# A change to a kernel

A Trainium2 kernel in Tile for eight cores. Each change is traced through the code before it is run; then its result is given, and at the end why.

## The inputs

From the reference program:

~~~python
kernel_name = 'mk_seq_postln_d1_jaxref_r4_942cfd'
~~~

The reference program's inputs, by name, type and shape, before any split over the cores:

~~~text
L0_attn_x: bfloat16 [4, 2048, 256]
L0_attn_sin: bfloat16 [1369, 16]
L0_attn_cos: bfloat16 [1369, 16]
L0_attn_w_qkv: bfloat16 [256, 768]
L0_attn_b_qkv: bfloat16 [768]
L0_attn_w_proj: bfloat16 [256, 256]
L0_attn_b_proj: bfloat16 [256]
L0_ffn_w_gate: bfloat16 [704, 256]
L0_ffn_w_up: bfloat16 [704, 256]
L0_ffn_w_down: bfloat16 [256, 704]
~~~

## The kernel

This version passes the check below. Lines that stand in the diff are not repeated here, as marked.

~~~python
import concourse.bass as bass
import concourse.tile as tile
from concourse import mybir
from concourse.masks import make_identity
F32 = mybir.dt.float32
BF16 = mybir.dt.bfloat16
I32 = mybir.dt.int32
ALU = mybir.AluOpType
ACTF = mybir.ActivationFunctionType
AX = mybir.AxisListType
N_TOK, C, H, DH = 2048, 256, 16, 16
N_ROPE = 1369
PREFIX = N_TOK - N_ROPE
OWN = N_TOK // 2
INTER = 704
GROUP = [list(range(8))]
ALL = ("core_a", "core_b", "hbm")
def input_shard_spec():
    return {
        "L0_attn_x": (("core_a", "core_b"), None, None),
        "L0_ffn_w_gate": (ALL, None),
        "L0_ffn_w_up": (ALL, None),
        "L0_ffn_w_down": (ALL, None),
    }
def kernel(tc, ins, outs):
    nc = tc.nc
    x = ins["L0_attn_x"]
    cos, sin = ins["L0_attn_cos"], ins["L0_attn_sin"]
    w_qkv, b_qkv = ins["L0_attn_w_qkv"], ins["L0_attn_b_qkv"]
    w_proj, b_proj = ins["L0_attn_w_proj"], ins["L0_attn_b_proj"]
    w_gate, w_up, w_down = ins["L0_ffn_w_gate"], ins["L0_ffn_w_up"], ins["L0_ffn_w_down"]
    out = outs[0]
    V, S, G, T, SY = nc.vector, nc.scalar, nc.gpsimd, nc.tensor, nc.sync
    from contextlib import ExitStack
    with ExitStack() as es:
        pool = lambda **k: es.enter_context(tc.tile_pool(**k))
        cst = pool(name="cst", bufs=1)
        dram = pool(name="dram", bufs=1, space=bass.MemoryType.DRAM)
        wk = pool(name="wk", bufs=2)
        pP = pool(name="pP", bufs=12)
        psS = es.enter_context(tc.psum_pool(name="psS", bufs=3))
        psO = es.enter_context(tc.psum_pool(name="psO", bufs=1))
# ... lines 43 to 223 stand in the diff
                    T.transpose(ps[:, (i * 2 + c) * 88 : (i * 2 + c + 1) * 88], gq[:, i, c * 128 : c * 128 + 128], ident[0:88, 0:88])
            for c in range(6):
                T.transpose(ps[:, 352 + c * 32 : 384 + c * 32], dq[:, c * 128 : c * 128 + 128], ident[0:32, 0:32])
# ... lines 227 to 245 stand in the diff
                for gi in range(2):
                    r = 32 * (2 * pr + gi)
                    kt = kt0 + k
                    T.matmul(
                        s[:, gi, k * Q : (k + 1) * Q],
# ... lines 251 to 285 stand in the diff
            V.reciprocal(rc[:], ps[:, :, :, 16])
            V.tensor_tensor(
# ... lines 288 to 311 stand in the diff
                    every_o[:].rearrange("p r t c -> p r (t c)"), obs[ci][:].rearrange("p t c -> p (t c)"),
# ... lines 313 to 409 stand in the diff
~~~

## The check

Each version is built for the chip and then run in the instruction-level simulator with its race detector on. The run must end, and the outputs must be finite and agree with the reference within bounds. A version can fail by a data race, a semaphore race, a deadlock, NaN or inf, wrong values, a read of memory that it has not written, or a refusal by the build. The simulator fills memory that was never written with NaN and refuses most reads of bytes that still belong to an earlier tile. Tile gives a tile its slot at its first write; tiles of one tag take their slots in the order in which the code first writes them, while other ready work may be reordered; a deadlock over slots is found when the kernel is built.

## Change 1, to the kernel above

~~~diff
--- before.py
+++ after.py
@@ -43,181 +43,182 @@
         psM = es.enter_context(tc.psum_pool(name="psM", bufs=1))
         pid = SY.partition_id()
         half = pid % 2
-        off_own = half * OWN
-        off_oth = (1 - half) * OWN
-        fill = cst.tile([97, 2, 112], BF16, name="fill")
-        V.memset(fill[:, 0], 1.0)
-        V.memset(fill[:, 1], 0.0)
-        cosP = dram.tile([N_TOK, DH], BF16, name="cosP")
-        sinP = dram.tile([N_TOK, DH], BF16, name="sinP")
-        for i, (tab, src) in enumerate(((cosP, cos), (sinP, sin))):
+        vpid = V.partition_id()
+        vhalf = vpid % 2
+        csn = cst.tile([128, 2, 16, DH], BF16, name="csn")
+        V.memset(csn[:, 0], 1.0)
+        V.memset(csn[:, 1], 0.0)
+        p0, j0 = PREFIX // 16, PREFIX % 16
+        for i, src in ((0, cos), (1, sin)):
             S.dma_start(
-                out=tab[0:PREFIX, :].flatten().rearrange("(p f) -> p f", p=97),
-                in_=fill[:, i],
+                out=csn[p0 + 1 : 128, i],
+                in_=src[16 - j0 : N_ROPE, :].rearrange("(p j) d -> p j d", j=16),
             )
-            S.dma_start(out=tab[PREFIX:N_TOK, :], in_=src[:, :])
+            S.dma_start(out=csn[p0 : p0 + 1, i, j0:16, :], in_=src[0 : 16 - j0, :].unsqueeze(0))
         xn = cst.tile([128, 16, C], BF16, name="xn")
-        for hf, off in ((0, off_own), (1, off_oth)):
-            for q in range(2):
-                SY.dma_start(
-                    out=xn[:, hf * 8 + q * 4 : hf * 8 + q * 4 + 4, :],
-                    in_=x[0, bass.ds(off, OWN), :].rearrange("(p j) c -> p j c", p=128)[
-                        :, q * 4 : q * 4 + 4, :
-                    ],
-                )
+        xv = x[0, :, :].rearrange("(p j) c -> p j c", j=16)
         wqkv = cst.tile([128, 2, 3 * C], BF16, name="wqkv")
-        S.dma_start(out=wqkv[:], in_=w_qkv[:, :].rearrange("(c p) n -> p c n", p=128))
+        wv_ = w_qkv[:, :].rearrange("(c p) n -> p c n", p=128)
+        for q in range(4):
+            hf = half if q < 2 else (1 - half)
+            SY.dma_start(
+                out=xn[:, q * 4 : q * 4 + 4, :],
+                in_=xv[:, bass.ds(hf * 8 + (q % 2) * 4, 4), :],
+            )
+            if q == 0:
+                S.dma_start(out=wqkv[:, :, 0 : 2 * C], in_=wv_[:, :, 0 : 2 * C])
         bqkv = cst.tile([1, 3 * C], BF16, name="bqkv")
         S.dma_start(out=bqkv[:], in_=b_qkv[:].unsqueeze(0))
-        csn = cst.tile([128, 2, 16, DH], BF16, name="csn")
-        for i, tab in ((0, cosP), (1, sinP)):
-            for hf, off in ((0, off_own), (1, off_oth)):
-                SY.dma_start(
-                    out=csn[:, i, hf * 8 : hf * 8 + 8, :],
-                    in_=tab[bass.ds(off, OWN), :].rearrange("(p j) d -> p j d", p=128),
-                )
+        S.dma_start(out=wqkv[:, :, 2 * C : 3 * C], in_=wv_[:, :, 2 * C : 3 * C])
         bv_bc = cst.tile([128, C], BF16, name="bv_bc")
-        G.dma_start(out=bv_bc[:], in_=b_qkv[2 * C : 3 * C].partition_broadcast(128))
+        SY.dma_start(out=bv_bc[:], in_=b_qkv[2 * C : 3 * C].partition_broadcast(128))
         bp_bc = cst.tile([128, C], BF16, name="bp_bc")
-        G.dma_start(out=bp_bc[:], in_=b_proj[:].partition_broadcast(128))
+        SY.dma_start(out=bp_bc[:], in_=b_proj[:].partition_broadcast(128))
         wp = cst.tile([128, 2, C], BF16, name="wp")
-        G.dma_start(out=wp[:], in_=w_proj[:, :].rearrange("(c p) n -> p c n", p=128))
+        SY.dma_start(out=wp[:], in_=w_proj[:, :].rearrange("(c p) n -> p c n", p=128))
         wgu = cst.tile([88, 2, C], BF16, name="wgu")
-        G.dma_start(out=wgu[:, 0, :], in_=w_gate[:, :])
-        G.dma_start(out=wgu[:, 1, :], in_=w_up[:, :])
+        SY.dma_start(out=wgu[:, 0, :], in_=w_gate[:, :])
+        SY.dma_start(out=wgu[:, 1, :], in_=w_up[:, :])
         wd = cst.tile([32, INTER], BF16, name="wd")
-        G.dma_start(out=wd[:], in_=w_down[:, :])
+        SY.dma_start(out=wd[:], in_=w_down[:, :])
+        es.enter_context(tc.manual_schedule(engines={
+            mybir.EngineType.PE, mybir.EngineType.Activation, mybir.EngineType.DVE, mybir.EngineType.Pool}))
+        ident = cst.tile([128, 128], BF16, name="ident")
+        make_identity(nc, ident[:])
         identf = cst.tile([128, 128], F32, name="identf")
-        make_identity(nc, identf[:])
-        ident = cst.tile([128, 128], BF16, name="ident")
-        V.tensor_copy(ident[:], identf[:])
         one1 = cst.tile([1, 1], BF16, name="one1")
-        V.memset(one1[:], 1.0)
+        G.memset(one1[:], 1.0)
+        warm = cst.tile([1, 1], F32, name="warm")
+        S.activation(warm[:], one1[:], ACTF.Exp)
         mhalf = cst.tile([128, 8], F32, name="mhalf")
-        G.memset(mhalf[:], -0.5)
-        dup = cst.tile([128, 4, 2, DH], BF16, name="dup")
-        dsum = cst.tile([128, 4, DH], BF16, name="dsum")
-        idv = ident[:].rearrange("p (g e d) -> p g e d", g=4, e=2)
-        V.tensor_tensor(out=dsum[:], in0=idv[:, :, 0, :], in1=idv[:, :, 1, :], op=ALU.add)
-        for e in range(2):
-            V.tensor_copy(dup[:, :, e, :], dsum[:])
-        wQK, bias_row = [], cst.tile([1, 2, H, 32], BF16, name="bias_row")
-        for i in range(2):
-            w = cst.tile([128, 2, H, 32], BF16, name=f"wqk{i}")
-            src = wqkv[:, :, i * C : (i + 1) * C].rearrange("p c (h d) -> p c h d", d=DH)
-            bsrc = bqkv[:, i * C : (i + 1) * C].rearrange("p (h d) -> p h d", d=DH)
-            for c in range(2):
-                V.tensor_copy(w[:, c, :, 0:16], src[:, c])
-                V.tensor_scalar(out=w[:, c, :, 16:24], in0=src[:, c, :, 8:16], scalar1=-1.0, scalar2=None, op0=ALU.mult)
-                V.tensor_copy(w[:, c, :, 24:32], src[:, c, :, 0:8])
-            G.tensor_copy(bias_row[:, i, :, 0:16], bsrc)
-            G.tensor_scalar(out=bias_row[:, i, :, 16:24], in0=bsrc[:, :, 8:16], scalar1=-1.0, scalar2=0.0, op0=ALU.mult, op1=ALU.add)
-            G.tensor_copy(bias_row[:, i, :, 24:32], bsrc[:, :, 0:8])
-            wQK.append(w)
-        bqk = cst.tile([128, 8], F32, name="bqk")
-        bps = psM.tile([128, 8], F32, name="bps", tag="M")
-        for i in range(2):
-            for hg in range(4):
-                T.matmul(
-                    bps[:, i * 4 + hg : i * 4 + hg + 1],
-                    lhsT=bias_row[:, i, hg * 4 : hg * 4 + 4, :].rearrange("p h e -> p (h e)"),
-                    rhs=one1[:], start=True, stop=True,
-                )
-        V.tensor_copy(bqk[:], bps[:])
         xT = [cst.tile([128, 2, 512], BF16, name=f"xT{i}") for i in range(4)]
         Tt = [cst.tile([128, 512], BF16, name=f"Tt{i}") for i in range(4)]
         KT = [[cst.tile([128, 512], BF16, name=f"KT{h}_{i}") for i in range(4)] for h in range(4)]
         QT = [[cst.tile([128, 512], BF16, name=f"QT{h}_{i}") for i in range(2)] for h in range(4)]
-        vA = [cst.tile([128, H, 32], BF16, name=f"vA{i}") for i in range(16)]
-        tn = cst.tile([128, 16, 4, 2, DH], BF16, name="tn")
-        for kt in range(16):
-            G.memset(vA[kt][:, :, 16:32], 0.0)
-            G.memset(vA[kt][:, :, 16:17], 1.0)
-        def ps_tile(early, shape, dt, name):
-            if early:
+        vA = [cst.tile([128, 4, H, 32], BF16, name=f"vA{i}") for i in range(4)]
+        tn = [cst.tile([128, 4, 4, 2, DH], BF16, name=f"tn{i}") for i in range(4)]
+        bx = cst.tile([128, 8, C], F32, name="bx")
+        bias_row = cst.tile([1, 2, H, 32], BF16, name="bias_row")
+        wQK = [cst.tile([128, 2, H, 32], BF16, name=f"wqk{i}") for i in range(2)]
+        bqk = cst.tile([128, 8], F32, name="bqk")
+        def spread(eng, dst, src):
+            eng.tensor_copy(dst[..., 0:16], src)
+            eng.tensor_scalar(out=dst[..., 16:24], in0=src[..., 8:16], scalar1=-1.0, scalar2=0.0, op0=ALU.mult, op1=ALU.add)
+            eng.tensor_copy(dst[..., 24:32], src[..., 0:8])
+        for i in range(2):
+            b_ = bqkv[:, i * C : (i + 1) * C].rearrange("p (h d) -> p h d", d=DH)
+            d_ = bias_row[:, i]
+            G.tensor_copy(d_[:, :, 0:16], b_)
+            G.tensor_scalar(out=d_[:, :, 16:24], in0=b_[:, :, 8:16], scalar1=-1.0, scalar2=0.0, op0=ALU.mult, op1=ALU.add)
+            G.tensor_copy(d_[:, :, 24:32], b_[:, :, 0:8])
+        G.tensor_copy(identf[:], ident[:])
+        G.memset(mhalf[:], -0.5)
+        for k in range(4):
+            G.memset(vA[k][:, :, :, 16:32], 0.0)
+            G.memset(vA[k][:, :, :, 16:17], 1.0)
+        def w_prep(i):
+            for c in range(2):
+                src = wqkv[:, c, i * C : (i + 1) * C].rearrange("p (h d) -> p h d", d=DH)
+                d_ = wQK[i][:, c]
+                V.tensor_copy(d_[:, :, 0:16], src)
+                V.tensor_scalar(out=d_[:, :, 16:24], in0=src[:, :, 8:16], scalar1=-1.0, scalar2=None, op0=ALU.mult)
+                V.tensor_copy(d_[:, :, 24:32], src[:, :, 0:8])
+        dup = cst.tile([128, 4, 2, DH], BF16, name="dup")
+        idv = ident[:].rearrange("p (g e d) -> p g e d", g=4, e=2)
+        for e in range(2):
+            V.tensor_tensor(out=dup[:, :, e, :], in0=idv[:, :, 0, :], in1=idv[:, :, 1, :], op=ALU.add)
+        def psum(slot, shape, dt, name):
+            if slot == "S":
                 return psS.tile(shape, dt, name=name, tag="S")
             return psM.tile(shape, dt, name=name, tag="M")
-        def do_xT(pc):
-            ps = ps_tile(True, [128, 2, 4, 128], BF16, "xps")
+        def tn_build(pc):
+            hf = vhalf if pc < 2 else (1 - vhalf)
+            for i in range(2):
+                V.tensor_copy(
+                    tn[pc][:, :, :, i, :],
+                    csn[:, i, bass.ds(hf * 8 + (pc % 2) * 4, 4), :].unsqueeze(2).to_broadcast([128, 4, 4, DH]),
+                )
+        def do_T(pc, eng, slot="S"):
+            ps = psum(slot, [128, 4, 128], BF16, "tps")
+            for j in range(4):
+                T.transpose(ps[:, j, :], tn[pc][:, j].rearrange("p g i d -> p (g i d)"), ident[:])
+            f = S.copy if eng == "S" else V.tensor_copy
+            f(Tt[pc][:], ps[:].rearrange("p j t -> p (j t)"))
+        def do_xT(pc, eng, slot="S"):
+            ps = psum(slot, [128, 2, 4, 128], BF16, "xps")
             for j in range(4):
                 for c in range(2):
                     T.transpose(ps[:, c, j, :], xn[:, pc * 4 + j, c * 128 : c * 128 + 128], ident[:])
-            V.tensor_copy(xT[pc][:], ps[:].rearrange("p c j t -> p c (j t)"))
-        def do_T(pc):
-            for i in range(2):
-                V.tensor_copy(
-                    tn[:, pc * 4 : pc * 4 + 4, :, i, :],
-                    csn[:, i, pc * 4 : pc * 4 + 4, :].unsqueeze(2).to_broadcast([128, 4, 4, DH]),
-                )
-            ps = ps_tile(True, [128, 4, 128], BF16, "tps")
-            for j in range(4):
-                T.transpose(ps[:, j, :], tn[:, pc * 4 + j].rearrange("p g i d -> p (g i d)"), ident[:])
-            S.copy(Tt[pc][:], ps[:].rearrange("p j t -> p (j t)"))
-        def qk_mm(i, hg, pc, early):
-            ps = ps_tile(early, [128, 512], F32, "qkps")
+            f = S.copy if eng == "S" else V.tensor_copy
+            f(xT[pc][:], ps[:].rearrange("p c j t -> p c (j t)"))
+        def qk_mm(i, hg, pc, slot):
+            ps = psum(slot, [128, 512], F32, "qkps")
             for c in range(2):
                 T.matmul(
                     ps[:], lhsT=wQK[i][:, c, hg * 4 : hg * 4 + 4, :].rearrange("p h e -> p (h e)"),
                     rhs=xT[pc][:, c, :], start=(c == 0), stop=(c == 1),
                 )
             return ps
-        def do_Q(hg, pc, early=False):
-            ps = qk_mm(0, hg, pc, early)
+        def do_K(hg, pc, slot="M"):
+            ps = qk_mm(1, hg, pc, slot)
             V.scalar_tensor_tensor(
-                out=QT[hg][pc][:], in0=ps[:], scalar=bqk[:, hg : hg + 1], in1=Tt[pc][:], op0=ALU.add, op1=ALU.mult
+                out=KT[hg][pc][:], in0=ps[:], scalar=bqk[:, 4 + hg : 5 + hg], in1=Tt[pc][:], op0=ALU.add, op1=ALU.mult
             )
-        def do_K(hg, pc, early=False):
-            ps = qk_mm(1, hg, pc, early)
-            kk = wk.tile([128, 512], BF16, name="kk", tag="kk")
+        def gen_Q(hg, pc, slot="M", eng="V"):
+            ps = qk_mm(0, hg, pc, slot)
+            qq = wk.tile([128, 512], BF16, name="qq", tag="qq")
             V.scalar_tensor_tensor(
-                out=kk[:], in0=ps[:], scalar=bqk[:, 4 + hg : 5 + hg], in1=Tt[pc][:], op0=ALU.add, op1=ALU.mult
+                out=qq[:], in0=ps[:], scalar=bqk[:, hg : hg + 1], in1=Tt[pc][:], op0=ALU.add, op1=ALU.mult
             )
-            ps2 = ps_tile(early, [128, 512], F32, "kdps")
-            T.matmul(ps2[:], lhsT=dup[:].rearrange("p g e d -> p (g e d)"), rhs=kk[:], start=True, stop=True)
-            if early:
-                S.copy(KT[hg][pc][:], ps2[:])
-            else:
-                V.tensor_copy(KT[hg][pc][:], ps2[:])
-        def do_V(kt, early=False):
-            ps = ps_tile(early, [128, C], F32, "vps")
-            for c in range(2):
-                T.matmul(
-                    ps[:], lhsT=xT[kt // 4][:, c, (kt % 4) * 128 : (kt % 4) * 128 + 128],
-                    rhs=wqkv[:, c, 2 * C : 3 * C], start=(c == 0), stop=(c == 1),
-                )
+            yield
+            ps2 = psum(slot, [128, 512], F32, "qdps")
+            T.matmul(ps2[:], lhsT=dup[:].rearrange("p g e d -> p (g e d)"), rhs=qq[:], start=True, stop=True)
+            (S.copy if eng == "S" else V.tensor_copy)(QT[hg][pc][:], ps2[:])
+            yield
+        def do_V4(pc, slot="S"):
+            ps = psum(slot, [128, 4, C], F32, "vps")
+            for j in range(4):
+                for c in range(2):
+                    T.matmul(
+                        ps[:, j], lhsT=xT[pc][:, c, j * 128 : j * 128 + 128],
+                        rhs=wqkv[:, c, 2 * C : 3 * C], start=(c == 0), stop=(c == 1),
+                    )
             V.tensor_tensor(
-                out=vA[kt][:, :, 0:16], in0=ps[:].rearrange("p (h d) -> p h d", d=DH),
-                in1=bv_bc[:].rearrange("p (h d) -> p h d", d=DH), op=ALU.add,
+                out=vA[pc][:, :, :, 0:16], in0=ps[:].rearrange("p j (h d) -> p j h d", d=DH),
+                in1=bv_bc[:].rearrange("p (h d) -> p h d", d=DH).unsqueeze(1).to_broadcast([128, 4, H, DH]), op=ALU.add,
             )
-        def quant(src, dst, P, nb, tg, half_scale=False):
-            n = nb * 16
+        def gen_quant(src, dst, P, nb, tg, half_scale=False):
             am = wk.tile([P, nb], F32, name="am" + tg, tag="am" + tg)
             sc = wk.tile([P, nb], F32, name="sc" + tg, tag="sc" + tg)
             rc = wk.tile([P, nb], F32, name="rc" + tg, tag="rc" + tg)
             v = wk.tile([P, nb, 16], F32, name="v" + tg, tag="v" + tg)
             m = wk.tile([P, nb, 16], F32, name="m" + tg, tag="m" + tg)
+            bc = lambda t: t[:].unsqueeze(2).to_broadcast([P, nb, 16])
             V.tensor_reduce(out=am[:], in_=src, axis=AX.X, op=ALU.max, apply_absolute_value=True)
             V.tensor_scalar(out=sc[:], in0=am[:], scalar1=(1.0 / 6.0) * (1 + 4e-7), scalar2=1e-12, op0=ALU.mult, op1=ALU.max)
             V.reciprocal(rc[:], sc[:])
-            bc = lambda t: t[:].unsqueeze(2).to_broadcast([P, nb, 16])
+            yield
             V.tensor_tensor(out=v[:], in0=src, in1=bc(rc), op=ALU.mult)
             V.tensor_scalar(out=m[:].bitcast(I32), in0=v[:].bitcast(I32), scalar1=0x7F800000, scalar2=None, op0=ALU.bitwise_and)
+            yield
             V.tensor_scalar(out=m[:], in0=m[:], scalar1=1.0, scalar2=1.5 * 2.0**22, op0=ALU.max, op1=ALU.mult)
             V.tensor_tensor(out=v[:], in0=v[:], in1=m[:], op=ALU.add)
+            yield
             V.tensor_tensor(out=v[:], in0=v[:], in1=m[:], op=ALU.subtract)
             if half_scale:
                 V.tensor_scalar(out=sc[:], in0=sc[:], scalar1=0.5, scalar2=None, op0=ALU.mult)
             V.tensor_tensor(out=dst, in0=v[:], in1=bc(sc), op=ALU.mult)
+            yield
+        blk = lambda ap: ap.rearrange("p (b e) -> p b e", e=16)
         mine = cst.tile([128, 544], BF16, name="mine")
         every = cst.tile([128, 8, 544], BF16, name="every")
-        def do_weights():
+        def gen_weights():
             gq = cst.tile([88, 2, C], BF16, name="gq")
             dq = cst.tile([32, 768], BF16, name="dq")
             V.memset(dq[:, INTER:768], 0.0)
             for i in range(2):
-                quant(wgu[:, i, :].rearrange("p (b e) -> p b e", e=16), gq[:, i, :].rearrange("p (b e) -> p b e", e=16),
-                      88, 16, "w", half_scale=(i == 1))
-            quant(wd[:].rearrange("p (b e) -> p b e", e=16), dq[:, 0:INTER].rearrange("p (b e) -> p b e", e=16), 32, 44, "h")
+                yield from gen_quant(blk(wgu[:, i, :]), blk(gq[:, i, :]), 88, 16, "w", half_scale=(i == 1))
+            yield from gen_quant(blk(wd[:]), blk(dq[:, 0:INTER]), 32, 44, "h")
             ps = psM.tile([128, 544], BF16, name="wps", tag="M")
             for i in range(2):
                 for c in range(2):
@@ -227,19 +228,23 @@
             V.tensor_copy(mine[:], ps[:])
             with tc.collective(replica_groups=GROUP, shared_outs=[every[:]], sems=1) as cc:
                 (recv,) = cc.sems
-                inc = cc.remote_dma_broadcast_einops(every[:], mine[:], remote_sem=recv, repeat="R p f -> S p R f")
+                cc.remote_dma_broadcast_einops(every[:], mine[:], remote_sem=recv, repeat="R p f -> S p R f")
                 cc.wait_inc(recv, 16, acquire=[every[:]])
-        bx = cst.tile([128, 8, C], F32, name="bx")
-        chunks = [(0, 512), (512, 256), (768, 128), (896, 128)]
+            yield
+        CH = [(0, 256), (256, 256), (512, 256), (768, 128), (896, 128)]
         steps = []
-        for ci, (q0, Q) in enumerate(chunks):
+        for ci, (q0, Q) in enumerate(CH):
+            KS = 512 // Q
             for hg in range(4):
-                KS = 512 // Q
                 for ktg in range(16 // KS):
                     for pr in range(2):
                         steps.append((ci, q0, Q, hg, ktg * KS, KS, pr))
-        def emit_S(st):
-            ci, q0, Q, hg, kt0, KS, pr = st
+        NP = len(steps) // 2
+        sts, Ps, ops, onat = {}, {}, {}, {}
+        def emit_S(i):
+            if i >= len(steps):
+                return
+            ci, q0, Q, hg, kt0, KS, pr = steps[i]
             s = psS.tile([128, 2, 512], F32, name="sT", tag="S")
             qc = q0 % 512
             for k in range(KS):
@@ -251,35 +256,38 @@
                         lhsT=KT[hg][kt // 4][r : r + 32, (kt % 4) * 128 : (kt % 4) * 128 + 128],
                         rhs=QT[hg][q0 // 512][r : r + 32, qc : qc + Q], start=True, stop=True,
                     )
-            return s
-        def emit_E(s):
+            sts[i] = s
+        def emit_E(i):
             p = pP.tile([128, 2, 512], BF16, name="pT", tag="P")
-            S.activation(p[:], s[:], ACTF.Exp, scale=0.25)
-            return p
-        ops = {}
-        onat = {}
-        def emit_PV(st, p):
-            ci, q0, Q, hg, kt0, KS, pr = st
-            if kt0 == 0 and pr == 0:
+            S.activation(p[:], sts.pop(i)[:], ACTF.Exp, scale=0.25)
+            Ps[i] = p
+        def emit_PV(g):
+            ci, q0, Q, hg, kt0, KS, _ = steps[2 * g]
+            if kt0 == 0:
                 ops[ci, hg] = psO.tile([128, Q], F32, name="oT", tag="O")
             o = ops[ci, hg]
             for k in range(KS):
-                for gi in range(2):
-                    g = 2 * pr + gi
-                    kt = kt0 + k
-                    T.matmul(
-                        o[32 * g : 32 * g + 32, :], lhsT=vA[kt][:, hg * 4 + g, :],
-                        rhs=p[:, gi, k * Q : (k + 1) * Q], start=(kt == 0), stop=(kt == 15),
-                    )
-            if kt0 + KS == 16 and pr == 1:
-                finish_hg(ci, q0, Q, hg, o)
-        def finish_hg(ci, q0, Q, hg, o):
+                for pr in range(2):
+                    p = Ps[2 * g + pr]
+                    for gi in range(2):
+                        h4 = 2 * pr + gi
+                        kt = kt0 + k
+                        T.matmul(
+                            o[32 * h4 : 32 * h4 + 32, :], lhsT=vA[kt // 4][:, kt % 4, hg * 4 + h4, :],
+                            rhs=p[:, gi, k * Q : (k + 1) * Q], start=(kt == 0), stop=(kt == 15),
+                        )
+            del Ps[2 * g], Ps[2 * g + 1]
+            return kt0 + KS == 16
+        def gen_finish_hg(ci, hg, slot="M"):
+            q0, Q = CH[ci]
             nt = Q // 128
+            o = ops.pop((ci, hg))
             if hg == 0:
                 onat[ci] = wk.tile([128, nt, C], BF16, name="onat", tag="onat")
             osb = wk.tile([128, Q], F32, name="osb", tag="osb")
             V.tensor_copy(osb[:], o[:])
-            ps = psM.tile([128, nt, 4, 32], F32, name="onps", tag="M")
+            yield
+            ps = psum(slot, [128, nt, 4, 32], F32, "onps")
             for t in range(nt):
                 T.transpose(ps[:, t].rearrange("p g e -> p (g e)"), osb[:, t * 128 : t * 128 + 128], identf[:])
             rc = wk.tile([128, nt, 4], F32, name="rcl", tag="rcl")
@@ -288,24 +296,81 @@
                 out=onat[ci][:, :, hg * 64 : hg * 64 + 64].rearrange("p t (g d) -> p t g d", d=DH),
                 in0=ps[:, :, :, 0:16], in1=rc[:].unsqueeze(3).to_broadcast([128, nt, 4, DH]), op=ALU.mult,
             )
-            if hg == 3:
-                finish_chunk(ci, q0, Q)
-        def rstd_of(src, tg):
-            st6 = wk.tile([128, 6], F32, name="st6" + tg, tag="st6" + tg)
-            mv = wk.tile([128, 2], F32, name="mv" + tg, tag="mv" + tg)
-            rs = wk.tile([128, 1], F32, name="rs" + tg, tag="rs" + tg)
-            V.bn_stats(st6[:], src)
-            V.bn_aggr(mv[:], st6[:])
-            V.tensor_scalar(out=rs[:], in0=mv[:, 1:2], scalar1=1e-5, scalar2=None, op0=ALU.add)
-            G.tensor_tensor(out=rs[:], in0=rs[:], in1=mhalf[:, 0:1], op=ALU.pow)
-            return mv, rs
+            yield
         obs = {}
-        def finish_chunk(ci, q0, Q):
-            nt = Q // 128
+        def gen_ln(src, dst, nt, tg):
+            st6 = wk.tile([128, nt, 6], F32, name="st6" + tg, tag="st6" + tg)
+            mv = wk.tile([128, nt, 2], F32, name="mv" + tg, tag="mv" + tg)
+            rs = wk.tile([128, nt], F32, name="rs" + tg, tag="rs" + tg)
+            for t in range(nt):
+                V.bn_stats(st6[:, t], src[:, t])
+                V.bn_aggr(mv[:, t], st6[:, t])
+            V.tensor_scalar(out=rs[:], in0=mv[:, :, 1], scalar1=1e-5, scalar2=None, op0=ALU.add)
+            G.tensor_tensor(out=rs[:], in0=rs[:], in1=mhalf[:, 0:nt], op=ALU.pow)
+            yield
+            for t in range(nt):
+                V.tensor_scalar(
+                    out=dst[:, t], in0=src[:, t], scalar1=mv[:, t, 0:1], scalar2=rs[:, t : t + 1], op0=ALU.subtract, op1=ALU.mult
+                )
+        def gen_ffn(ci, slot="M"):
+            q0, Q = CH[ci]
+            nt, j = Q // 128, q0 // 128
+            on = onat.pop(ci)
+            ps = psum(slot, [128, nt, 2, 128], BF16, "otps")
+            for t in range(nt):
+                for c in range(2):
+                    T.transpose(ps[:, t, c, :], on[:, t, c * 128 : c * 128 + 128], ident[:])
+            oTb = wk.tile([128, nt, 2, 128], BF16, name="oTb", tag="oTb")
+            V.tensor_copy(oTb[:], ps[:])
+            yield
+            yp = psum(slot, [128, nt, C], F32, "yp")
+            for t in range(nt):
+                for c in range(2):
+                    T.matmul(yp[:, t], lhsT=oTb[:, t, c, :], rhs=wp[:, c, :], start=(c == 0), stop=(c == 1))
+            y = wk.tile([128, nt, C], F32, name="y", tag="y")
+            V.tensor_tensor(out=y[:], in0=yp[:], in1=bx[:, j : j + nt, :], op=ALU.add)
+            x1 = wk.tile([128, nt, C], F32, name="x1", tag="x1")
+            yield from gen_ln(y, x1, nt, "a")
+            yield
+            xq = wk.tile([128, nt, C], BF16, name="xq", tag="xq")
+            f_ = lambda a: a[:].rearrange("p t (b e) -> p (t b) e", e=16)
+            yield from gen_quant(f_(x1), f_(xq), 128, nt * 16, "x")
+            ps = psum(slot, [128, nt, 2, 128], BF16, "xqps")
+            for t in range(nt):
+                for c in range(2):
+                    T.transpose(ps[:, t, c, :], xq[:, t, c * 128 : c * 128 + 128], ident[:])
+            xqT = wk.tile([128, nt, 2, 128], BF16, name="xqT", tag="xqT")
+            V.tensor_copy(xqT[:], ps[:])
+            yield
             obs[ci] = wk.tile([128, nt, C], BF16, name="ob", tag="ob")
-            for t in range(nt):
-                ffn_tile(ci, q0 // 128 + t, t)
-            every_o = cst.tile([128, 8, nt, C], BF16, name=f"every_o", tag="every_o")
+            hs = [wk.tile([128, INTER], F32, name="h", tag="h") for _ in range(nt)]
+            prev = None
+            for t in range(nt):
+                h = hs[t]
+                for s in range(4):
+                    gu = psum(slot, [128, 2, 2, 88], F32, "gu")
+                    for i in range(2):
+                        for c in range(2):
+                            o = (i * 2 + c) * 88
+                            T.matmul(
+                                gu[:, i], lhsT=xqT[:, t, c, :], rhs=every[:, 2 * s : 2 * s + 2, o : o + 88],
+                                start=(c == 0), stop=(c == 1),
+                            )
+                    th = wk.tile([128, 2, 88], F32, name="th", tag="th")
+                    if prev is not None:
+                        next(prev, None)
+                    yield lambda: S.activation(th[:], gu[:, 0], ACTF.Tanh, scale=0.5)
+                    V.scalar_tensor_tensor(out=th[:], in0=th[:], scalar=1.0, in1=gu[:, 0], op0=ALU.add, op1=ALU.mult)
+                    V.tensor_tensor(
+                        out=h[:, s * 176 : s * 176 + 176].rearrange("p (r n) -> p r n", r=2), in0=th[:], in1=gu[:, 1], op=ALU.mult
+                    )
+                if prev is not None:
+                    for _ in prev:
+                        yield
+                prev = gen_down(ci, t, h, x1, slot)
+            for _ in prev:
+                yield
+            every_o = cst.tile([128, 8, nt, C], BF16, name="every_o", tag="every_o")
             with tc.collective(replica_groups=GROUP, shared_outs=[every_o[:]], sems=1) as cc:
                 (recv,) = cc.sems
                 cc.remote_dma_broadcast_einops(
@@ -313,97 +378,134 @@
                     remote_sem=recv, repeat="R p f -> S p R f",
                 )
                 cc.wait_inc(recv, 16, acquire=[every_o[:]])
-            dst = out[:, :, :].rearrange("b (h p j) c -> p (b h) j c", h=2, p=128)
-            j0 = q0 // 128
+            dst = out[:, :, :].rearrange("b (p h j) c -> p b h j c", h=2, p=128)
             for r in range(8):
-                SY.dma_start(out=dst[:, r, j0 : j0 + nt, :], in_=every_o[:, r])
-        def ffn_tile(ci, j, t):
-            ps = psM.tile([128, 2, 128], BF16, name="otps", tag="M")
-            for c in range(2):
-                T.transpose(ps[:, c, :], onat[ci][:, t, c * 128 : c * 128 + 128], ident[:])
-            oTb = wk.tile([128, 2, 128], BF16, name="oTb", tag="oTb")
-            V.tensor_copy(oTb[:], ps[:])
-            yp = psM.tile([128, C], F32, name="yp", tag="M")
-            for c in range(2):
-                T.matmul(yp[:], lhsT=oTb[:, c, :], rhs=wp[:, c, :], start=(c == 0), stop=(c == 1))
-            y = wk.tile([128, C], F32, name="y", tag="y")
-            V.tensor_tensor(out=y[:], in0=yp[:], in1=bx[:, j, :], op=ALU.add)
-            mv, rs = rstd_of(y[:], "a")
-            x1 = wk.tile([128, C], F32, name="x1", tag="x1")
-            V.tensor_scalar(out=x1[:], in0=y[:], scalar1=mv[:, 0:1], scalar2=rs[:, 0:1], op0=ALU.subtract, op1=ALU.mult)
-            xq = wk.tile([128, C], BF16, name="xq", tag="xq")
-            quant(x1[:].rearrange("p (b e) -> p b e", e=16), xq[:].rearrange("p (b e) -> p b e", e=16), 128, 16, "x")
-            ps = psM.tile([128, 2, 128], BF16, name="xqps", tag="M")
-            for c in range(2):
-                T.transpose(ps[:, c, :], xq[:, c * 128 : c * 128 + 128], ident[:])
-            xqT = wk.tile([128, 2, 128], BF16, name="xqT", tag="xqT")
-            V.tensor_copy(xqT[:], ps[:])
-            h = wk.tile([128, INTER], F32, name="h", tag="h")
-            for s in range(4):
-                gu = psM.tile([128, 2, 2, 88], F32, name="gu", tag="M")
-                for i in range(2):
-                    for c in range(2):
-                        o = (i * 2 + c) * 88
-                        T.matmul(
-                            gu[:, i], lhsT=xqT[:, c, :], rhs=every[:, 2 * s : 2 * s + 2, o : o + 88],
-                            start=(c == 0), stop=(c == 1),
-                        )
-                th = wk.tile([128, 2, 88], F32, name="th", tag="th")
-                S.activation(th[:], gu[:, 0], ACTF.Tanh, scale=0.5)
-                V.scalar_tensor_tensor(out=th[:], in0=th[:], scalar=1.0, in1=gu[:, 0], op0=ALU.add, op1=ALU.mult)
-                V.tensor_tensor(
-                    out=h[:, s * 176 : s * 176 + 176].rearrange("p (r n) -> p r n", r=2), in0=th[:], in1=gu[:, 1], op=ALU.mult
-                )
+                SY.dma_start(out=dst[:, r // 2, r % 2, j : j + nt, :], in_=every_o[:, r])
+        def gen_down(ci, t, h, x1, slot):
             hq = wk.tile([128, 768], BF16, name="hq", tag="hq")
             V.memset(hq[:, INTER:768], 0.0)
-            quant(h[:].rearrange("p (b e) -> p b e", e=16), hq[:, 0:INTER].rearrange("p (b e) -> p b e", e=16), 128, 44, "h")
-            ps = psM.tile([128, 6, 128], BF16, name="hqps", tag="M")
+            yield from gen_quant(blk(h[:]), blk(hq[:, 0:INTER]), 128, 44, "h")
+            ps = psum(slot, [128, 6, 128], BF16, "hqps")
             for c in range(6):
                 T.transpose(ps[:, c, :], hq[:, c * 128 : c * 128 + 128], ident[:])
             hqT = wk.tile([128, 6, 128], BF16, name="hqT", tag="hqT")
             V.tensor_copy(hqT[:], ps[:])
-            y2 = psM.tile([128, C], F32, name="y2", tag="M")
+            yield
+            y2 = psum(slot, [128, C], F32, "y2")
             for c in range(6):
                 T.matmul(
                     y2[:].rearrange("p (r n) -> p r n", r=8), lhsT=hqT[:, c, :], rhs=every[:, :, 352 + c * 32 : 384 + c * 32],
                     start=(c == 0), stop=(c == 5),
                 )
-            z = wk.tile([128, C], F32, name="z", tag="z")
-            V.tensor_tensor(out=z[:], in0=y2[:], in1=x1[:], op=ALU.add)
-            mv, rs = rstd_of(z[:], "b")
-            V.tensor_scalar(out=obs[ci][:, t, :], in0=z[:], scalar1=mv[:, 0:1], scalar2=rs[:, 0:1], op0=ALU.subtract, op1=ALU.mult)
+            z = wk.tile([128, 1, C], F32, name="z", tag="z")
+            V.tensor_tensor(out=z[:, 0], in0=y2[:], in1=x1[:, t], op=ALU.add)
+            yield from gen_ln(z, obs[ci][:, t : t + 1], 1, "b")
+            yield
+        def run(g):
+            for fn in g:
+                if fn is not None:
+                    fn()
+        tn_build(0)
+        w_prep(1)
+        w_prep(0)
+        do_T(0, "S")
+        do_xT(0, "V")
+        bps = psM.tile([128, 8], F32, name="bps", tag="M")
+        for i in range(2):
+            for hg in range(4):
+                T.matmul(
+                    bps[:, i * 4 + hg : i * 4 + hg + 1],
+                    lhsT=bias_row[:, i, hg * 4 : hg * 4 + 4, :].rearrange("p h e -> p (h e)"),
+                    rhs=one1[:], start=True, stop=True,
+                )
+        V.tensor_copy(bqk[:], bps[:])
+        gq0 = gen_Q(0, 0, "S", "S")
+        next(gq0)
+        do_K(0, 0, "S")
+        run(gq0)
+        emit_S(0)
+        emit_S(1)
+        for pc in range(1, 4):
+            tn_build(pc)
+        for pc in range(1, 4):
+            do_T(pc, "V", "M")
+            do_xT(pc, "V", "M")
+            do_K(0, pc, "M")
+            if pc == 1:
+                emit_S(2)
+        from collections import deque
+        early = deque()
         for pc in range(4):
-            do_xT(pc)
-            do_T(pc)
-            if pc < 2:
-                do_Q(0, pc, True)
-            do_K(0, pc, True)
-        bg = []
-        for kt in range(16):
-            bg.append(lambda kt=kt: do_V(kt))
-        bg.append(lambda: [
-            G.tensor_tensor(out=bx[:, j, :], in0=xn[:, j, :], in1=bp_bc[:], op=ALU.add) for j in range(8)
-        ])
-        bg2 = []
+            early.append(lambda pc=pc: do_V4(pc))
+        def gen_K(hg):
+            for pc in range(4):
+                do_K(hg, pc)
+                yield
+        def gen_misc():
+            for j in range(8):
+                G.tensor_tensor(out=bx[:, j, :], in0=xn[:, j, :], in1=bp_bc[:], op=ALU.add)
+            yield
+        bg = deque()
         for hg in range(1, 4):
-            for pc in range(4):
-                bg2.append(lambda hg=hg, pc=pc: do_K(hg, pc))
-                if pc < 2:
-                    bg2.append(lambda hg=hg, pc=pc: do_Q(hg, pc))
-        LOOK = 3
-        sts, Ps = {}, {}
-        for i in range(LOOK):
-            sts[i] = emit_S(steps[i])
-        for i, st in enumerate(steps):
-            Ps[i] = emit_E(sts.pop(i))
-            if i + LOOK < len(steps):
-                sts[i + LOOK] = emit_S(steps[i + LOOK])
-            if bg:
-                bg.pop(0)()
-                if i % 2 == 0 and bg:
-                    bg.pop(0)()
-            elif bg2 and i % 3 == 0:
-                bg2.pop(0)()
-            if i == 40:
-                do_weights()
-            emit_PV(st, Ps.pop(i))
+            bg.append(gen_K(hg))
+            bg.append(gen_Q(hg, 0))
+        bg.append(gen_misc())
+        bg.append(gen_weights())
+        for hg in range(4):
+            bg.append(gen_Q(hg, 1))
+        pri = deque()
+        deferred = []
+        LAG = 4
+        pv_next = 0
+        for g in range(NP):
+            emit_E(2 * g)
+            for fn in deferred:
+                fn()
+            deferred = []
+            emit_E(2 * g + 1)
+            emit_S(2 * g + 3)
+            emit_S(2 * g + 4)
+            lag = LAG if g < NP - 12 else max(1, LAG - (g - (NP - 12)) // 3)
+            while pv_next <= g - lag:
+                if emit_PV(pv_next):
+                    ci, _, _, hg, _, _, _ = steps[2 * pv_next]
+                    pri.append(gen_finish_hg(ci, hg))
+                    if hg == 3 and ci < len(CH) - 1:
+                        bg.append(("ffn", ci))
+                pv_next += 1
+            if early and g % 2 == 0:
+                early.popleft()()
+            if pri:
+                try:
+                    next(pri[0])
+                except StopIteration:
+                    pri.popleft()
+            nq = 1 if g >= 8 else 1
+            while nq > 0 and bg:
+                if isinstance(bg[0], tuple):
+                    if pri:
+                        break
+                    bg[0] = gen_ffn(bg[0][1])
+                try:
+                    fn = next(bg[0])
+                    nq -= 1
+                    if fn is not None:
+                        deferred.append(fn)
+                except StopIteration:
+                    bg.popleft()
+        for fn in deferred:
+            fn()
+        while bg:
+            if isinstance(bg[0], tuple):
+                while pri:
+                    run(pri.popleft())
+                bg[0] = gen_ffn(bg[0][1])
+            run(bg.popleft())
+        while pv_next < NP:
+            if emit_PV(pv_next):
+                ci, _, _, hg, _, _, _ = steps[2 * pv_next]
+                pri.append(gen_finish_hg(ci, hg, "S"))
+            pv_next += 1
+        while pri:
+            run(pri.popleft())
+        run(gen_ffn(len(CH) - 1, "S"))
~~~

### Trace

1. Hunks in order.
- Inputs: `cosP`/`sinP` in DRAM and `fill` go. `csn` [128,2,16,16] is memset, then partly overwritten by DMA. `xn` is loaded through `xv` (token = p*16+j), and wqkv in two parts. Constants move from G to SY.
- `tc.manual_schedule(engines={PE, Activation, DVE, Pool})` is entered.
- `ident` is now made in BF16 and `identf` copied from it. `vA` and `tn` are each split into four tiles.
- The dup matmul moves from K to Q. `do_V4` takes an "S" tile [128,4,256] F32.
- `gen_quant`, `gen_weights`, `gen_finish_hg`, `gen_ffn` and `gen_down` become generators. `gen_ffn` yields a lambda holding the Tanh.
- Chunks become five, 256/256/256/128/128. `emit_PV` takes a pair of steps.
- The output view becomes `"b (p h j) c -> p b h j c"`.
- The driver loop uses deques `early`, `bg`, `pri` and a `deferred` list. Tags are S (3 slots), O (1), M (`psM`, `bufs=1`).

2. Is `csn` loaded rightly? PREFIX = 2048-1369 = 679, so p0 = 42 and j0 = 7. Rows 9..1368 are 1360 = 85*16, and partitions 43..127 number 85. Row 42 takes j 7..15, nine entries, from `src[0:9]`. The rest keeps 1.0 and 0.0 from the two memsets, so every byte has a writer.

3. Do token order and output agree? For q<2, xn takes j from `half*8`, the own half, and positions 0..7 are own. `tn_build` uses `vhalf` with the same formula. The output puts core r at b = r//2, h = r%2, j offset `q0//128`. The mapping is consistent.

4. Does moving dup to Q change the scores? Formerly Q kept [q*cos, rot(q)*sin] against a K whose two halves were summed and duplicated. Now K keeps the split form and Q is summed and duplicated. Either way, duplicating one summed side makes the 32-long product the product of the two rotated vectors. Values hold.

5. PSUM space: S is at most 2*512*4 = 4096 bytes, two banks, and `vps` 4*256*4 = 4096 matches. Three slots make six banks. M peaks at 2048 (`xps`, `qkps`, `yp` with nt=2), one bank; O is 1024, one bank. Eight banks in all, as the Trainium skill's PSUM page gives.

6. Does each Q and K exist before its `emit_S`? Before the loop, K for hg 0 and QT[0][0] are made. `bg` advances one yield per g: gen_K(1) at g=0..3, gen_Q(1,0) at g=4,5. Step 16, the first of hg 1, is emitted at 2g+4=16, so g=6, one trip later. Step 128 (chunk 2, QT[.][1]) comes at g=62, and the gen_Q(hg,1) yields take g=32..39. `vA[3]` is written at g=6, and PV pair 6 (kt 12) runs at g=10. All are in time.

7. Can `do_V4` in S block? At g=0, S2, S3 and S4 are outstanding and `vps` needs S2's slot, freed by E2 on ACT at g=1. E2 depends only on S2's matmuls, earlier on PE. It drains. pT: at lag 4 about ten tiles are live, of 12.

8. Next, tag M, one slot, with generators that may stop while holding it. Most finish their reads before yielding: `gen_Q` reads `qkps` then yields, and `gen_quant` holds no PSUM. `gen_ffn` is different: `gu = psum(slot, ...)` is written by matmuls, then `yield lambda: S.activation(th[:], gu[:, 0], ...)`, and only after resumption do `V.scalar_tensor_tensor(... in1=gu[:, 0] ...)` and `V.tensor_tensor(... in1=gu[:, 1] ...)` get emitted. So gu is alive across a yield. What else may take M in that gap?

9. First candidate: `next(prev, None)`, called between gu's matmuls and the yield. `gen_down` first passes `gen_quant`, which yields four times, and s = 0..3 makes exactly four calls. `hqps` is taken only in the later `for _ in prev`. That one closes.

10. Second candidate: `pri`. In each trip the loop runs `next(pri[0])` before `next(bg[0])`, and `if pri: break` guards only a tuple, that is, the start of an ffn. Once gen_ffn has begun, a new `gen_finish_hg(ci, hg)` with default slot "M" may cut in. Timing is needed.

11. Counting `bg` yields before ffn: K and Q 3*(4+2)=18, misc 1, weights 4+4+4+1=13, gen_Q(hg,1) 4*2=8; total 40, at g=0..39. Chunk 0 has 4*8=32 pairs; pair 31 is PV'd at g=35 (lag 4), which appends ("ffn",0). Its finish uses g=35 and 36 and is popped at g=37. At g=40 `pri` is empty, so ffn 0 starts with nt=2.

12. ffn 0 by trips: g=40 `otps`; 41 `yp` and ln's first part; 42 ln's rest; 43..46 quant; 47 `xqps`; 48..51 gu for t=0, s=0..3; 52..55 gu for t=1. Every trip of 48..55 ends with a gu unread by V.

13. `pri` by trips: a finish is queued every eight pairs. Pair 39 gives g=43, whose second step at 44 is harmless. Pair 47 (chunk 1, hg 1) is PV'd at g=51: at 51 it copies `osb`, and at 52 it runs `ps = psum(slot, [128, nt, 4, 32], F32, "onps")` in M.

14. At g=52 the emission order is: E(104), deferred Tanh of gu(t=0,s=3), E(105), S, PV; then pri: PE transposes into onps, `V.reciprocal(rc[:], ps[:, :, :, 16])`, V.tensor_tensor; then bg: V.scalar_tensor_tensor reading gu(s=3). onps's first write needs the slot gu(s=3) holds. That slot is free only after V's two gu reads. On V these stand behind the reciprocal, which needs the onps transposes. PE waits for V and V waits for PE.

15. Could reordering save it? DVE and PE are named in `manual_schedule(engines=...)`, whose name and argument mean that these engines follow the written order. Its body is not printed. If V were free to hoist the gu reads, the cycle would open; under the fixed order it cannot. Nor does another buffer help: `psM` is `bufs=1` and both calls take the default slot.

16. Remaining places, briefly. In the tail, `pri` is drained by `run` before a new ffn begins there, and the last chunk uses "S" with no interleaving. `h` has two slots for `hs` of two. `osb` is copied from O in the trip of its finish.

17. Weighing: values, loads and space hold. The fault met first is the cycle over the single M slot between gu(t=0,s=3) and onps at g=52, fixed by the code's counts and not by timing. The forecast is a deadlock, expected already when the kernel is built, with the meaning of the manual schedule the only doubt.

Verdict before the run: it deadlocks (chance of passing: 9 in 100).

### Result

The version deadlocked.

~~~text
concourse.bass_interp.DeadlockException: Deadlock detected!
Tile onps_1843 (needed by I-1844, InstMatmult from kernel.py::292) is waiting for a slot of tag 'M' of pool 'psM' (bufs=1); all of that tag's slots are held by gu_1813.
If the tiles on a line above must be live at the same time, raise bufs= for their tag or give some of them another tag.
Core 0, ins I-1845, InstMatmult from kernel.py::292 deadlocked waiting for instruction I-1844, InstMatmult from kernel.py::292 to start in instruction I-1845
Core 0, ins I-1847, InstReciprocal from kernel.py::294 deadlocked waiting for instruction I-1844, InstMatmult from kernel.py::292 to complete in instruction I-1847
Core 0, ins I-1847, InstReciprocal from kernel.py::294 deadlocked waiting for instruction I-1845, InstMatmult from kernel.py::292 to complete in instruction I-1847
Core 0, ins I-1848, InstTensorTensor from kernel.py::295 deadlocked waiting for instruction I-1844, InstMatmult from kernel.py::292 to complete in instruction I-1848
Core 0, ins I-1848, InstTensorTensor from kernel.py::295 deadlocked waiting for instruction I-1845, InstMatmult from kernel.py::292 to complete in instruction I-1848
Core 0, ins I-1848, InstTensorTensor from kernel.py::295 deadlocked waiting for instruction I-1847, InstReciprocal from kernel.py::294 to complete in instruction I-1848
Core 0, ins I-1849, InstTensorScalarPtr from kernel.py::363 deadlocked waiting for instruction I-1848, InstTensorTensor from kernel.py::295 to start in instruction I-1849
Core 0, ins I-1850, InstTensorTensor from kernel.py::364 deadlocked waiting for instruction I-1849, InstTensorScalarPtr from kernel.py::363 to complete in instruction I-1850
Core 0, ins I-1852, InstMatmult from kernel.py::355 deadlocked waiting for instruction I-1845, InstMatmult from kernel.py::292 to start in instruction I-1852
Core 0, ins I-1852, InstMatmult from kernel.py::355 deadlock
~~~

## Trying a fix

Steps 8 and 10 to 14 found it: gu_1813 holds the one slot of 'M' while onps_1843 asks for it. The gu reads (lines 363, 364) stand behind I-1847 and I-1848. The loop's onps can leave 'M'; delaying its whole generator would delay the osb copy that frees O.

~~~diff
--- before.py
+++ after.py
@@ -470,5 +470,5 @@
                 if emit_PV(pv_next):
                     ci, _, _, hg, _, _, _ = steps[2 * pv_next]
-                    pri.append(gen_finish_hg(ci, hg))
+                    pri.append(gen_finish_hg(ci, hg, "S"))
                     if hg == 3 and ci < len(CH) - 1:
                         bg.append(("ffn", ci))
~~~

With onps in S, only bg's generators take M inside the loop, one after another. At trip g onps waits for the slot of S tile 2g+2, freed by the first Exp of trip g+1; that Exp needs no later PE or V work, and its pT is about the ninth live of 12. onps adds no PSUM, since it is smaller than sT. The new wait resembles do_V4's. Wrong values or a race later in the run remain the main doubt. Chance of passing: 77 in 100.

The patched version passed the check.

The pass confirms that moving the loop's `onps` to tag S removes the cycle; the patched version was not run on a chip. The patch cures the fault and keeps the five chunks, the generators and the deferred Tanh. In exchange `onps` competes for the three S slots and waits for the next trip's first Exp. The run does not test separately the count of nine live pT tiles.

## Why change 1 failed

The deciding rule is that the readers that release a slot must not stand, on engines that keep their written order, behind work that needs the tile waiting for that slot. Asking for the slot before those readers are emitted is not wrong by itself: the patched `onps` does so in S, and the Exp that it waits for needs nothing behind it. In M the `gu` reads stood on Vector behind the reciprocal and the multiply that need `onps`. The cycle follows from `bufs=1`, the code's emission order and the message's Vector order. The old kernel emitted each `gu` and its readers in one unbroken `ffn_tile` call, so nothing could come between.

On a chip. The build stops while the instructions are being ordered, so no program exists and nothing reaches a chip.

The trace in hindsight. The cause was reached properly: steps 8, 10 and 14 give it, and the message bears out the order of the engines that step 15 inferred from the unseen body of `manual_schedule`, by showing I-1849 waiting for I-1848 to start. The counts of steps 11 to 13 hold. One detail of step 1 is false: `vA` is not split into four tiles but merged from sixteen into four, and only `tn` is split; the fault does not depend on it. No printed line ties the gu number in the message to s=3; that is likely. Step 7's reasoning about `do_V4` in S also fits the patched version, where `onps` waits for an Exp that needs nothing behind it.

To carry over. When straight-line emission becomes interleaved generators under a kept engine order, check at every yield which tiles that fill a tag's slots still have unemitted readers, whether another generator can ask for that tag before them, and whether those readers would then stand behind work that needs the new tile.
